# A change to a kernel

A Trainium2 kernel in Tile. Each change is traced through the code before it is run; then its result is given, and at the end why.

## The inputs

From the reference program:

~~~python
kernel_name = 'mk_recurrent_d1_jaxref_r4_487fc5'
def setup_inputs(seed: int=0):
    np.random.seed(seed)
    _w = jnp.asarray
    def _L0_attn_setup():
        import jax, jax.numpy as jnp
        import numpy as np
        HIDDEN = 512
        KEY = 512
        EPS = 1e-05
        key = jax.random.key(seed)
        k1, k2, k3 = jax.random.split(key, 3)
        B, S = (4, 512)
        x = jax.random.normal(k1, (B, S, HIDDEN), dtype=jnp.float32)
        bq = 1.0 / np.sqrt(HIDDEN)
        qkv = jax.random.uniform(k2, (HIDDEN, KEY * 3), minval=-bq, maxval=bq, dtype=jnp.float32)
        bo = 1.0 / np.sqrt(KEY)
        o_proj = jax.random.uniform(k3, (KEY, HIDDEN), minval=-bo, maxval=bo, dtype=jnp.float32)
        gamma = jnp.ones((HIDDEN,), dtype=jnp.float32)
        beta = jnp.zeros((HIDDEN,), dtype=jnp.float32)
        return {'x': x, 'qkv': qkv, 'o_proj': o_proj, 'gamma': gamma, 'beta': beta}
    _L0_attn_in = _L0_attn_setup()
    def _L0_ffn_setup():
        import jax, jax.numpy as jnp
        import numpy as np
        E, TOP_K, D, H = (8, 2, 512, 352)
        B, S = (2, 512)
        key = jax.random.key(seed)
        ks = jax.random.split(key, 8)
        x = jax.random.normal(ks[0], (B, S, D), dtype=jnp.float32)
        gate_w = jax.random.normal(ks[1], (E, D), dtype=jnp.float32) * (1.0 / np.sqrt(D))
        gate_b = jax.random.normal(ks[2], (E,), dtype=jnp.float32) * 0.01
        bias = jnp.zeros((E,), dtype=jnp.float32)
        w1 = jax.random.normal(ks[3], (E, H, D), dtype=jnp.float32) * (1.0 / np.sqrt(D))
        b1 = jax.random.normal(ks[4], (E, H), dtype=jnp.float32) * 0.01
        w2 = jax.random.normal(ks[5], (E, D, H), dtype=jnp.float32) * (1.0 / np.sqrt(H))
        b2 = jax.random.normal(ks[6], (E, D), dtype=jnp.float32) * 0.01
        return {'x': x, 'gate_w': gate_w, 'gate_b': gate_b, 'bias': bias, 'w1': w1, 'b1': b1, 'w2': w2, 'b2': b2}
    _L0_ffn_in = _L0_ffn_setup()
    _d = {'L0_attn_x': _L0_attn_in['x'], 'L0_attn_qkv': _L0_attn_in['qkv'], 'L0_attn_o_proj': _L0_attn_in['o_proj'], 'L0_attn_gamma': _L0_attn_in['gamma'], 'L0_attn_beta': _L0_attn_in['beta'], 'L0_ffn_gate_w': _L0_ffn_in['gate_w'], 'L0_ffn_gate_b': _L0_ffn_in['gate_b'], 'L0_ffn_bias': _L0_ffn_in['bias'], 'L0_ffn_w1': _L0_ffn_in['w1'], 'L0_ffn_b1': _L0_ffn_in['b1'], 'L0_ffn_w2': _L0_ffn_in['w2'], 'L0_ffn_b2': _L0_ffn_in['b2']}
    _x0 = _d['L0_attn_x']
    _d['L0_attn_x'] = jax.random.normal(jax.random.fold_in(jax.random.key(seed), 1), (2, 2048, 512), dtype=_x0.dtype)
    del _x0
    return _d
~~~

## The kernel

This version passes the check below. Parts that the changes do not touch are left out, as marked.

~~~python
import math
from contextlib import ExitStack
import concourse.bass as bass
import concourse.tile as tile
from concourse import mybir
from concourse.bass import ts
from concourse.masks import make_identity
from concourse._compat import with_exitstack
F32 = mybir.dt.float32
BF16 = mybir.dt.bfloat16
I32 = mybir.dt.int32
U16 = mybir.dt.uint16
AF = mybir.ActivationFunctionType
ALU = mybir.AluOpType
AX = mybir.AxisListType
PSUM = bass.MemoryType.PSUM
DRAM = bass.MemoryType.DRAM
P = 128
EPS = 1e-5
HUGE = 3.0e38
@with_exitstack
def gated_attention_moe(
# ... lines 23 to 37 left out
):
    nc = tc.nc
    B, S, D = x.shape
    E, _, H = w1_t.shape
    KEY = o_proj.shape[0]
    NT = B * S // P
    BT = 4
    TB = BT * P
    NB = NT // BT
    NBB = S // TB
    ND = D // P
    NK = KEY // P
    HCH = [(h, min(P, H - h)) for h in range(0, H, P)]
    NH = len(HCH)
    HL = HCH[-1][1]
    HALF = P // 2
    FULL = -((E * (P - 1) - 2 * NT * P) // P)
    NS = -(-((2 * NT * P + E * (HALF - 1)) // HALF) // 2)
    NSP = NS + NS % 2
    NJ = FULL + 2 * (NS - FULL)
    assert HL < P and HL % 32 == 0 and D == 512 and TB == 512
    xb = x.rearrange("b (n p) d -> p (b n) d", p=P)
    ob = out.rearrange("b (n p) d -> p (b n) d", p=P)
    dram = ctx.enter_context(tc.tile_pool(name="dram", bufs=1, space=DRAM))
    ZW = 2 * D + 32
    zu_d = dram.tile([NT * P, ZW], U16, name="zu_d")
    y_d = dram.tile([NS * P, D], F32, name="y_d")
    kt_d = [dram.tile([P, ND, TB], F32, name=f"kt_d{b}") for b in range(NB)]
    qt_d = [dram.tile([P, ND, TB], F32, name=f"qt_d{b}") for b in range(NB)]
    v_d = [dram.tile([P, BT, D], F32, name=f"v_d{b}") for b in range(NB)]
    zu_rows = zu_d.rearrange("(n p) d -> p n d", p=P)
    y_rows = y_d.rearrange("(n p) d -> p n d", p=P)
    const = ctx.enter_context(tc.tile_pool(name="const", bufs=1))
    ident = const.tile([P, P], F32, name="ident")
    make_identity(nc, ident)
    gam = const.tile([P, ND], F32, name="gam")
    bet = const.tile([P, ND], F32, name="bet")
    posi = [const.tile([P, NT], I32, name=f"posi{k}") for k in range(2)]
    share = [const.tile([P, 1, NT], F32, name=f"share{k}") for k in range(2)]
    toki = const.tile([P, NSP], I32, name="toki")
    eidi = const.tile([P, NJ], I32, name="eidi")
    b1sel = const.tile([P, NH, NJ], F32, name="b1sel")
    xscale = const.tile([P, NT], F32, name="xscale")
    xshift = const.tile([P, NT], F32, name="xshift")
    def rstd_of(pool, v, n, tag):
        def small(t):
            return pool.tile([P, BT, n], F32, name=f"{t}_{tag}", tag=f"{t}_{tag}")
# ... lines 85 to 96 left out
    w1p = wp.enter_context(tc.tile_pool(name="w1p", bufs=1))
    w1 = w1p.tile([P, E, ND, H], F32, name="w1")
    stage_a = ExitStack()
    right = lambda st, **k: st.enter_context(tc.tile_pool(side="right", **k))
    psum = lambda st, **k: st.enter_context(tc.tile_pool(space=PSUM, **k))
# ... lines 102 to 105 left out
    wqk = mp.tile([P, ND, D], F32, name="wqk")
    wvo = mp.tile([P, ND, D], F32, name="wvo")
# ... lines 108 to 115 left out
    zus = [zup.tile([P, ZW], U16, name=f"zu_{i}", tag=f"zu_{i}", bufs=1) for i in range(BT)]
# ... lines 117 to 119 left out
    def load(b):
        xt = xp.tile([P, BT, D], F32, name=f"x_{b}", tag="x")
        for t in range(BT):
            nc.sync.dma_start(out=xt[:, t, :], in_=xb[:, b * BT + t, :])
        xin[b] = xt
    GW = P // ND
    gw = const.tile([P, ND, GW], F32, name="gw")
    nc.vector.memset(gw, 0.0)
    b1s = const.tile([P, NH, E], F32, name="b1s")
    nc.vector.memset(b1s, 0.0)
    gb = const.tile([P, E, 1], F32, name="gb")
    gbias = const.tile([P, E, 1], F32, name="gbias")
    def load_small():
        nc.sync.dma_start(out=gam, in_=gamma)
        nc.sync.dma_start(out=bet, in_=beta)
        nc.sync.dma_start(out=gw[:, :, :E], in_=gate_wt.rearrange("(c p) e -> p c e", p=P))
        for c, (h0, hn) in enumerate(HCH):
            nc.sync.dma_start(out=b1s[:hn, c, :], in_=b1_t[h0 : h0 + hn, :])
        nc.sync.dma_start(out=gb[:, :, 0], in_=gate_b.to_broadcast([P, E]))
        nc.sync.dma_start(out=gbias[:, :, 0], in_=gate_bias.to_broadcast([P, E]))
    def load_w1(e):
        nc.sync.dma_start(
            out=w1[:, e, :, :], in_=w1_t[e].rearrange("(c p) h -> p c h", p=P)
        )
    fold_st = ExitStack()
    raw = right(fold_st, name="raw", bufs=1)
    srcs = [qkv_t[i * KEY : (i + 1) * KEY, :] for i in range(3)] + [o_proj]
    parts = [raw.tile([P, NK, D], F32, name=f"w_{i}", tag=f"w_{i}") for i in range(4)]
    def load_raw(c, pair):
        for i, queue in zip(pair, (nc.sync, nc.scalar)):
            queue.dma_start(out=parts[i][:, c, :], in_=srcs[i][ts(c, P), :])
    def fold(dst, lhs, rhs, scale):
        pws = [ps_p.tile([P, D], F32, name=f"pw_{r}", tag="pp") for r in range(ND)]
        for c in range(NK):
            for r in range(ND):
                nc.tensor.matmul(
                    pws[r], lhsT=lhs[:, c, ts(r, P)], rhs=rhs[:, c, :],
                    start=(c == 0), stop=(c == NK - 1),
                )
        for r in range(ND):
            nc.scalar.mul(dst[:, r, :], pws[r], scale)
    sc = const.tile([P, E, NT], F32, name="sc")
    kts, zts, ratios, zs_of, zuts, pgs = {}, {}, {}, {}, {}, {}
    BY_TE = 1
    def norm(b):
        xt = xin.pop(b)
        mv = sm.tile([P, BT, 2], F32, name=f"mv_{b}", tag="mv")
        for t in range(BT):
            st = sm.tile([P, 6], F32, name=f"st_{b}_{t}", tag="st")
            nc.vector.bn_stats(st, xt[:, t, :])
            nc.vector.bn_aggr(mv[:, t, :], st)
        va = sm.tile([P, BT, 2], F32, name=f"va_{b}", tag="va")
        nc.vector.tensor_scalar(va[:, :, 0:1], mv[:, :, 1:2], EPS, None, ALU.add)
        nc.vector.tensor_scalar(
            va[:, :, 1:2], mv[:, :, 1:2], 1.0 + EPS, EPS * EPS, ALU.mult, ALU.add
# ... lines 175 to 177 left out
        for t in range(BT):
            z = zp.tile([P, D], F32, name=f"z_{b}_{t}", tag="z")
# ... lines 180 to 183 left out
        ratio = sm.tile([P, BT, 1], F32, name=f"ratio_{b}", tag="ratio", bufs=4)
# ... lines 185 to 191 left out
        for t in range(BT):
# ... lines 193 to 198 left out
            if b >= BY_TE:
                zuT = zup.tile([P, 2 * ND, P], U16, name=f"zuT_{b}_{t}", tag="zuT", bufs=BT + 2)
# ... lines 201 to 206 left out
    def keys(b):
        zs = zs_of.pop(b)
        zT = ztp.tile([P, ND, TB], F32, name=f"zT_{b}", tag="zT")
        kT = kp.tile([P, ND, TB], F32, name=f"kT_{b}", tag="kT")
        if b < BY_TE:
            for c in range(ND):
                pt = ps_t.tile([P, TB], F32, name=f"pz_{b}_{c}", tag="pt")
                for t in range(BT):
                    nc.tensor.transpose(pt[:, ts(t, P)], zs[t][:, ts(c, P)], ident)
                nc.scalar.copy(zT[:, c, :], pt)
        else:
            for t in range(BT):
                nc.vector.tensor_copy(
                    zT[:, :, ts(t, P)].bitcast(U16).rearrange("p c (t h) -> p c t h", h=2),
                    zuts.pop((b, t)).rearrange("p (h c) t -> p c t h", h=2),
                )
        for c in range(ND):
# ... lines 224 to 229 left out
    def score(b):
        zT = zts.pop(b)
        pg = ps_g.tile([P, TB], F32, name=f"pg_{b}", tag="pg")
        for c in range(ND):
            nc.tensor.matmul(
                pg[c * GW : (c + 1) * GW, :], lhsT=gw[:, c, :], rhs=zT[:, c, :],
                start=True, stop=True,
            )
        pgs[b] = pg
    def sum_scores(b):
        part = zp.tile([P, TB], F32, name=f"part_{b}", tag="part", bufs=1)
        nc.scalar.copy(part, pgs.pop(b))
        pgs[b] = part
    def keep_scores(b):
        part, ratio = pgs.pop(b), ratios.pop(b)
        pgt = ps_g.tile([P, BT, ND, GW], F32, name=f"pgt_{b}", tag="pgt")
        for t in range(BT):
# ... lines 247 to 249 left out
        sums = sm.tile([P, E, BT], F32, name=f"sums_{b}", tag="sums")
# ... lines 251 to 257 left out
    def unit(b, u):
        kT = kts[b]
        po = ps_p.tile([P, TB], F32, name=f"pj_{b}_{u}", tag="pp")
        r = u % ND
        for c in range(ND):
            if u < ND:
# ... lines 264 to 266 left out
                )
            else:
                nc.tensor.matmul(
                    po, lhsT=kT[:, c, ts(r, P)], rhs=wvo[:, c, :],
                    start=(c == 0), stop=(c == ND - 1),
                )
        o = stg.tile([P, TB], F32, name=f"j_{b}_{u}", tag="stg")
        nc.scalar.copy(o, po)
        nc.scalar.dma_start(out=(qt_d if u < ND else v_d)[b][:, r, :], in_=o)
    GROUP = 8
    def route():
        with ExitStack() as rt:
            rp = rt.enter_context(tc.tile_pool(name="rp", bufs=1))
            hot = rt.enter_context(tc.tile_pool(name="hot", bufs=2))
            ps_r = psum(rt, name="ps_r", bufs=1)
            G = [P, E, NT]
            rank = rp.tile(G, F32, name="rank")
            for e in range(E):
                nc.gpsimd.memset(rank[:, e, :], float(E - e))
            tri = rp.tile([P, P], BF16, name="tri")
# ... lines 287 to 291 left out
            ones_b = rp.tile([P, P], BF16, name="ones_b")
            nc.gpsimd.memset(ones_b, 1.0)
            ones = rp.tile([P, E * NT], F32, name="ones")
            nc.gpsimd.memset(ones, 1.0)
            def counting(name, n, step=1, cm=0, dt=F32):
                i = rp.tile([P, n], I32, name=f"{name}_i")
                nc.gpsimd.iota(i, pattern=[[step, n]], base=0, channel_multiplier=cm)
                f = rp.tile([P, n], dt, name=name)
                nc.vector.tensor_copy(f, i)
                return f
            full = counting("full", NT, step=P)
            half_i = rp.tile([P, NJ], I32, name="half_i")
# ... lines 304 to 307 left out
            half = rp.tile([P, NJ], F32, name="half")
# ... lines 309 to 314 left out
            def over_e(dst, src, op):
                nc.vector.tensor_reduce(dst, src.rearrange("p e t -> p t e"), AX.X, op)
            def best(scores, k):
                m = rp.tile([P, 1, NT], F32, name=f"m{k}")
                over_e(m[:, 0, :], scores, ALU.max)
                oh = rp.tile(G, F32, name=f"oh{k}")
                nc.vector.tensor_tensor(oh, scores, m.to_broadcast(G), ALU.is_equal)
                nc.vector.tensor_tensor(oh, oh, rank, ALU.mult)
                w = rp.tile([P, 1, NT], F32, name=f"w{k}")
                over_e(w[:, 0, :], oh, ALU.max)
                nc.vector.tensor_tensor(oh, oh, w.to_broadcast(G), ALU.is_equal)
                return m, oh
            m1, oh1 = best(sc, 1)
            sc2 = rp.tile(G, F32, name="sc2")
            nc.vector.tensor_scalar(sc2, oh1, -2.0, 1.0, ALU.mult, ALU.add)
            nc.vector.tensor_scalar(sc2, sc2, HUGE, None, ALU.mult)
            nc.vector.tensor_tensor(sc2, sc2, sc, ALU.min)
            m2, oh2 = best(sc2, 2)
            ex = rp.tile([P, 1, NT], F32, name="ex")
            nc.vector.tensor_tensor(ex, m2, m1, ALU.subtract)
            nc.scalar.activation(ex, ex, AF.Exp)
            nc.vector.tensor_scalar(share[0], ex, 1.0, None, ALU.add)
            nc.vector.reciprocal(share[0], share[0])
            nc.vector.tensor_tensor(share[1], ex, share[0], ALU.mult)
            chosen = rp.tile(G, BF16, name="chosen")
# ... lines 340 to 342 left out
            cum = ps_r.tile([P, E * NT], F32, name="cum")
            nc.tensor.matmul(cum, lhsT=tri, rhs=flat, start=True, stop=True)
            tot_p = ps_r.tile([P, E * NT], F32, name="tot_p")
            nc.tensor.matmul(tot_p, lhsT=ones_b, rhs=flat, start=True, stop=True)
            tot = rp.tile([P, E * NT], F32, name="tot")
            nc.vector.tensor_copy(tot, tot_p)
            incl = rp.tile(G, F32, name="incl")
# ... lines 350 to 352 left out
            excl = rp.tile(G, F32, name="excl")
# ... lines 354 to 356 left out
            count = rp.tile([P, E, 1], F32, name="count")
# ... lines 358 to 360 left out
            short = rp.tile([P, E, 1], F32, name="short")
            nc.vector.tensor_scalar(short, count, 1.0 - P, None, ALU.add)
            more = rp.tile([P, E, NT], F32, name="more")
            nc.vector.tensor_tensor(
                more, short.to_broadcast(G), full.unsqueeze(1).to_broadcast(G), ALU.is_ge
            )
            halves = rp.tile([P, 2, E, 1], F32, name="halves")
            nc.vector.tensor_reduce(halves[:, 0, :, 0], more, AX.X, ALU.add)
            nc.vector.tensor_scalar(halves[:, 0], halves[:, 0], 2.0, None, ALU.mult)
            rest = rp.tile([P, E, 1], F32, name="rest")
            nc.vector.scalar_tensor_tensor(
                rest, halves[:, 0], -float(HALF), count, ALU.mult, ALU.add
            )
            nc.vector.tensor_scalar(halves[:, 1], rest, 0.0, None, ALU.is_gt)
            nc.vector.scalar_tensor_tensor(
                halves[:, 1], rest, float(HALF), halves[:, 1], ALU.is_gt, ALU.add
            )
            behind = rp.tile([P, 2, E, 1], F32, name="behind")
# ... lines 379 to 382 left out
            first = rp.tile([P, 2, E, 1], F32, name="first")
            nc.vector.tensor_tensor(first, behind, halves, ALU.subtract)
            shift = rp.tile([P, E, 1], F32, name="shift")
# ... lines 386 to 388 left out
            end = rp.tile([P, E, 1], F32, name="end")
            nc.vector.tensor_scalar(end, behind[:, 0], float(HALF), None, ALU.mult)
            jump = rp.tile([P, E, 1], F32, name="jump")
            nc.vector.scalar_tensor_tensor(
# ... lines 393 to 401 left out
            inv_p = ps_r.tile([P, 2, NSP], F32, name="inv_p")
            yield 4
            groups = []
            def invert():
                at, which, k, t0 = groups.pop()
                for i in range(GROUP):
                    nc.tensor.matmul(
                        inv_p, lhsT=at[:, i, :], rhs=which[:, i, :, :],
                        start=(k == 0 and t0 + i == 0), stop=(k == 1 and t0 + i == NT - 1),
                    )
            for k, oh in enumerate((oh1, oh2)):
                nc.vector.tensor_tensor(oh, oh, excl, ALU.mult)
                pos = rp.tile([P, NT], F32, name=f"pos{k}")
                over_e(pos, oh, ALU.add)
                nc.vector.tensor_copy(posi[k], pos)
                parts_i = rp.tile([P, 2, NT], I32, name=f"parts_i{k}")
                nc.vector.tensor_scalar(
                    parts_i[:, 0, :], posi[k], 7, None, ALU.arith_shift_right
                )
                nc.vector.tensor_scalar(parts_i[:, 1, :], posi[k], P - 1, None, ALU.bitwise_and)
                part = rp.tile([P, 2, NT], BF16, name=f"part{k}")
                nc.vector.tensor_copy(part, parts_i)
                for t0 in range(0, NT, GROUP):
                    def along(v, n):
                        return v[:, t0 : t0 + GROUP].unsqueeze(2).to_broadcast([P, GROUP, n])
                    at = hot.tile([P, GROUP, P], BF16, name=f"at_{k}_{t0}", tag="at")
# ... lines 428 to 431 left out
                    mine = hot.tile([P, GROUP, NSP], BF16, name=f"mine_{k}_{t0}", tag="mine")
# ... lines 433 to 436 left out
                    which = hot.tile([P, GROUP, 2, NSP], BF16, name=f"which_{k}_{t0}", tag="which")
# ... lines 438 to 445 left out
            inv = rp.tile([P, 2, NSP], F32, name="inv")
            nc.vector.tensor_copy(inv, inv_p)
            tokf = rp.tile([P, NSP], F32, name="tokf")
# ... lines 449 to 454 left out
            GS = [P, E, NJ]
            ge = rp.tile(GS, F32, name="ge")
            begun = []
            for k in range(2):
# ... lines 459 to 461 left out
                n = rp.tile([P, NJ], F32, name=f"begun{k}")
                over_e(n, ge, ALU.add)
                begun.append(n)
            eid = rp.tile([P, NJ], F32, name="eid")
            nc.vector.scalar_tensor_tensor(eid, begun[1], 0.0, begun[0], ALU.is_equal, ALU.mult)
            nc.vector.tensor_tensor(eid, eid, begun[1], ALU.add)
            nc.vector.tensor_scalar(eid, eid, -1.0, None, ALU.add)
            nc.vector.tensor_copy(eidi, eid)
            for e in range(E):
                nc.vector.tensor_scalar(ge[:, e, :], eid, float(e), None, ALU.is_equal)
            for c in range(NH):
                for e in range(E):
                    if e == 0:
                        nc.vector.tensor_scalar(
                            b1sel[:, c, :], ge[:, e, :], b1s[:, c, e : e + 1], None, ALU.mult
                        )
                    else:
                        nc.vector.scalar_tensor_tensor(
                            b1sel[:, c, :], ge[:, e, :], b1s[:, c, e : e + 1], b1sel[:, c, :],
                            ALU.mult, ALU.add,
                        )
    def both(b):
        score(b)
        sum_scores(b)
    units = [(b, u) for b in range(NB) for u in range(2 * ND)]
    between = {}
    def put(i, f, *args):
        between.setdefault(i, []).append((f, args))
    STEP = 6
    ROUTE = 22
    LAST = len(units) - ROUTE - 1
    put(1, keep_scores, 0)
    for b in range(1, NB):
        at = LAST - 5 - STEP * (NB - 1 - b) if b > 1 else 1
        put(at, keys, b)
        put(at + 3, both, b)
# ... lines 498 to 518 left out
    for i in range(LAST + 1):
        unit(*units.pop(0))
        for f, args in between.pop(i, []):
            f(*args)
    norm_a.close()
    w2p = wp.enter_context(tc.tile_pool(name="w2p", bufs=1, reuse_waits="tile"))
    w2 = w2p.tile([P, E, NH, D], F32, name="w2")
    full_rows = (NH - 1) * P
    def load_w2(e):
        nc.sync.dma_start(
            out=w2[:, e, : NH - 1, :],
            in_=w2_t[e, :full_rows, :].rearrange("(c p) d -> p c d", p=P),
        )
        nc.sync.dma_start(out=w2[:HL, e, NH - 1, :], in_=w2_t[e, full_rows:, :])
        nc.sync.dma_start(out=w2[HL : HL + 1, e, NH - 1, :], in_=b2[e : e + 1, :])
    st = ExitStack()
    xsp = st.enter_context(tc.tile_pool(name="xsp", bufs=6))
    xss = {}
    FIRST = 5
    def gather(i):
        xs = xsp.tile([P, ZW], U16, name=f"xs_{i}", tag="xs")
        nc.gpsimd.indirect_dma_start(
            out=xs, out_offset=None, in_=zu_d,
            in_offset=bass.IndirectOffsetOnAxis(ap=toki[:, i : i + 1], axis=0),
        )
        xss[i] = xs
    w2_left = list(range(E))
    done = LAST
    for n in route():
        for _ in range(n):
            unit(*units.pop(0))
            done += 1
            for f, args in between.pop(done, []):
                f(*args)
            if not between and w2_left:
                load_w2(w2_left.pop(0))
    att = ctx.enter_context(ExitStack())
    aks, aqs, avs = {}, {}, {}
    def fetch(store, pool, src, name, tag):
        def part(b, c):
            if c == 0:
                store[b] = pool().tile([P, src[b].shape[1], src[b].shape[2]], F32, name=f"{name}_{b}", tag=tag)
            nc.sync.dma_start(out=store[b][:, c, :], in_=src[b][:, c, :])
        return part
    def fetch_q(n, c):
        b, t = divmod(seq[2 * n] // 2, BT // 2)
        if c == 0:
            aqs[seq[2 * n] // 2] = qp2.tile([P, ND, 2 * P], F32, name=f"q2_{n}", tag="qT")
        half = slice(c * ND // 2, (c + 1) * ND // 2)
        nc.sync.dma_start(
            out=aqs[seq[2 * n] // 2][:, half, :], in_=qt_d[b][:, half, ts(t, 2 * P)]
        )
    assert B == 2 and NBB == 4
    seq = [t for t in reversed(range(NBB * BT))]
    seq += [NBB * BT + t for t in (6, 7, 0, 1, 4, 5, 2, 3, 8, 9, 10, 11, 12, 13, 14, 15)]
    assert all(seq[s] // 2 == seq[s + 1] // 2 for s in range(0, NT, 2))
    fetch_k = fetch(aks, lambda: kp2, kt_d, "k2", "kT")
    fetch_v = fetch(avs, lambda: vp, v_d, "v2", "v")
    NQ = 3
    early = [(fetch_k, b, c) for b in range(NBB) for c in range(ND)]
    early += [(fetch_q, n, c) for n in range(NQ) for c in range(2)]
    NHU = 4
    DOWN = 3
    xtp = st.enter_context(tc.tile_pool(name="xtp", bufs=2))
    hp = st.enter_context(tc.tile_pool(name="hp", bufs=2))
    yp = st.enter_context(tc.tile_pool(name="yp", bufs=3))
    htp = st.enter_context(tc.tile_pool(name="htp", bufs=1))
    hus = []
    for i in range(NHU):
        hu = htp.tile([P, 2, NH * P], U16, name=f"hu_{i}", tag=f"hu_{i}")
        nc.gpsimd.memset(hu[:, :, H:], 0)
        nc.gpsimd.memset(hu[:, 1, H : H + 1], 0x3F80)
        hus.append(hu)
    xhs, xts, phs, huTs, hts, experts = {}, {}, {}, {}, {}, {}
    def turn(i):
        xh = xtp.tile([P, 2 * ND, P], U16, name=f"xhT_{i}", tag="xhT", bufs=3)
        nc.sync.dma_start_transpose(out=xh, in_=xss[i][:, : 2 * D])
        xhs[i] = xh
    def join(i):
        xT = xtp.tile([P, ND, P], F32, name=f"xT_{i}", tag="xT")
        nc.vector.tensor_copy(
            xT.bitcast(U16).rearrange("p c (t h) -> p c t h", h=2),
            xhs.pop(i).rearrange("p (h c) t -> p c t h", h=2),
        )
        xts[i] = xT
    def places(i):
        if i < FULL:
            return [(slice(0, P), i)]
        return [(slice(k * HALF, (k + 1) * HALF), 2 * i - FULL + k) for k in range(2)]
    def expert(j, engine):
        return nc.values_load(
            eidi[0:1, j : j + 1], engines=[engine], min_val=0, max_val=E - 1,
            skip_runtime_bounds_check_because="a sum of E comparisons, the first of them true, less one",
        )
    def copy_w1(i):
        if i >= FULL:
            ev = expert(places(i)[1][1], mybir.EngineType.Activation)
            nc.scalar.copy(w1c, w1[:, bass.ds(ev, 1), :, :].rearrange("p o c h -> p (o c) h"))
    def copy_w2(i):
        if i >= FULL:
            ev = expert(places(i)[1][1], mybir.EngineType.DVE)
            for rows, c in ((P, slice(0, NH - 1)), (HL + 1, slice(NH - 1, NH))):
                nc.vector.tensor_copy(
                    w2c[:rows, c, :],
                    w2[:rows, bass.ds(ev, 1), c, :].rearrange("p o c d -> p (o c) d"),
                )
    def up(i):
        ev = experts[i] = expert(places(i)[0][1], mybir.EngineType.PE)
        xT = xts.pop(i)
        ph = ps_a.tile([P, TB], F32, name=f"ph_{i}", tag="a")[:, :H]
        for c in range(ND):
# ... lines 630 to 637 left out
    def turn_h(i):
        h = hp.tile([P, H], F32, name=f"h_{i}", tag="h")
        nc.scalar.mul(h, phs.pop(i), xss.pop(i)[:, 2 * D : 2 * D + 2].bitcast(F32))
        hu = hus[i % NHU]
        nc.gpsimd.tensor_copy(
            hu[:, :, :H], h.bitcast(U16).rearrange("p (d h) -> p h d", h=2)
        )
        huT = hp.tile([P, 2 * NH, P], U16, name=f"huT_{i}", tag="huT", bufs=3)
        nc.sync.dma_start_transpose(out=huT, in_=hu.rearrange("p h d -> p (h d)"))
        huTs[i] = huT
    def join_h(i):
        ht = hp.tile([P, NH, P], F32, name=f"ht_{i}", tag="ht", bufs=3)
        nc.vector.tensor_copy(
            ht.bitcast(U16).rearrange("p c (t h) -> p c t h", h=2),
            huTs.pop(i).rearrange("p (h c) t -> p c t h", h=2),
        )
        for c, (h0, hn) in enumerate(HCH):
            for at, j in places(i):
                nc.scalar.activation(
                    ht[:hn, c, at], ht[:hn, c, at], AF.Silu, bias=b1sel[:hn, c, j : j + 1]
                )
        hts[i] = ht
    def down(i):
        ht = hts.pop(i)
        ev = experts.pop(i)
        py = ps_b.tile([P, D], F32, name=f"py_{i}", tag="b")
        for c, (_, hn) in enumerate(HCH):
            k = hn + 1 if c == NH - 1 else hn
            rhs = [w2[:k, bass.ds(ev, 1), c, :].rearrange("p o d -> p (o d)")]
            rhs += [w2c[:k, c, :] for _ in places(i)[1:]]
# ... lines 668 to 673 left out
    def keep_y(i):
        y = yp.tile([P, D], F32, name=f"y_{i}", tag="y")
        nc.vector.tensor_copy(y, pys.pop(i))
        nc.sync.dma_start(out=y_rows[:, i, :], in_=y)
    pys = {}
    def experts_step(i):
        def at(f, k):
            if 0 <= i + k < NS:
                f(i + k)
# ... lines 683 to 692 left out
        at(down, -DOWN)
    widths, scored, halves, turned, sums, gates, outs = {}, {}, {}, {}, {}, {}, {}
    OUT = 4
    def place(s):
        b, t = divmod(seq[s], BT)
        return b, t, b - b % NBB
    def chunk_scores(s, j):
        b, t, first = place(s)
        w = widths[s][j]
        ps = ps_a.tile([P, TB], F32, name=f"ps_{s}_{j}", tag="a")
        for c in range(ND):
            nc.tensor.matmul(
                ps[:, :w], lhsT=aqs[seq[s] // 2][:, c, ts(t % 2, P)], rhs=aks[first + j][:, c, :w],
                start=(c == 0), stop=(c == ND - 1),
            )
        if first + j == b:
            nc.vector.tensor_tensor(ps[:, w - P : w], ps[:, w - P : w], keep, ALU.min)
        nc.vector.tensor_reduce(scored[s][0][:, j : j + 1], ps[:, :w], AX.X, ALU.max)
        scored[s][2].append(ps)
    def begin_scores(s):
        b, t, first = place(s)
        widths[s] = [TB] * (b - first) + [(t + 1) * P]
        mx = sm.tile([P, NBB], F32, name=f"mx_{s}", tag="mx")
        nm = sm.tile([P, 1], F32, name=f"nm_{s}", tag="nm")
        scored[s] = mx, nm, []
    def end_scores(s):
        mx, nm, _ = scored[s]
        nc.vector.tensor_reduce(nm, mx[:, : len(widths[s])], AX.X, ALU.max, negate=True)
    for i in range(-5, 0):
        experts_step(i)
        for _ in range(min(2, len(units) - 1) if i < -1 else len(units)):
            unit(*units.pop(0))
    stage_a.close()
    kp2 = right(att, name="kp2", bufs=NBB)
    qp2 = right(att, name="qp2", bufs=NQ)
    ps_b = psum(att, name="ps_b", bufs=3)
# ... lines 729 to 731 left out
    w1c = wcp.tile([P, ND, H], F32, name="w1c")
    w2c = wcp.tile([P, NH, D], F32, name="w2c")
    keep = sm.tile([P, P], F32, name="keep", tag="keep", bufs=1)
# ... lines 735 to 739 left out
    for i in range(NS):
        experts_step(i)
        if i >= 8 and i % 2 == 0 and early:
            f, b, c = early.pop(0)
            f(b, c)
    begin_scores(0)
    for j in range(len(widths[0])):
        chunk_scores(0, j)
    for i in range(NS, NS + DOWN + 2):
# ... lines 749 to 753 left out
    left = lambda **k: att.enter_context(tc.tile_pool(reuse_waits="tile", **k))
    pp = left(name="pp", bufs=3)
    php = left(name="php", bufs=3)
    tp = left(name="tp", bufs=3)
    vp = left(name="vp2", bufs=NBB)
    cp = left(name="cp", bufs=1)
    op = left(name="op", bufs=2)
    def exponentials(s):
        _, nm, chunks = scored.pop(s)
        rs = sm.tile([P, NBB], F32, name=f"rs_{s}", tag="rs")
        sums[s], halves[s] = rs, []
        for j, w in enumerate(widths[s]):
            pr = pp.tile([P, TB], F32, name=f"pr_{s}_{j}", tag="pr")
            nc.scalar.activation(
                pr[:, :w], chunks[j][:, :w], AF.Exp, bias=nm, accum_out=rs[:, j : j + 1]
            )
            pu = php.tile([P, 2 * TB], U16, name=f"pu_{s}_{j}", tag="pu")
            nc.gpsimd.tensor_copy(
                pu[:, : 2 * w].rearrange("p (h d) -> p h d", h=2),
                pr[:, :w].bitcast(U16).rearrange("p (d h) -> p h d", h=2),
            )
            puT = php.tile([P, 2 * BT, P], U16, name=f"puT_{s}_{j}", tag="puT", bufs=5)
            nc.sync.dma_start_transpose(out=puT[:, : 2 * w // P, :], in_=pu[:, : 2 * w])
            halves[s].append(puT)
    def join_p(s, j):
        w = widths[s][j]
        if j == 0:
            turned[s] = tp.tile([P, NBB * TB], F32, name=f"pT_{s}", tag="pT")
        nc.vector.tensor_copy(
            turned[s][:, j * TB : j * TB + w].bitcast(U16).rearrange("p (i t h) -> p i t h", t=P, h=2),
            halves[s][j][:, : 2 * w // P, :].rearrange("p (h i) t -> p i t h", h=2),
        )
    def values(s):
        po = ps_b.tile([P, D], F32, name=f"po_{s}", tag="b")
        product(po, s, 0, place_keys(s), slice(0, D))
        outs[s] = po
    def place_keys(s):
        return place(s)[1] + 1 + (place(s)[0] - place(s)[2]) * BT
    def product(dst, s, k0, k1, cols, start=True):
        first = place(s)[2]
        for k in range(k0, k1):
            nc.tensor.matmul(
                dst, lhsT=turned[s][:, ts(k, P)], rhs=avs[first + k // BT][:, k % BT, cols],
                start=(start and k == k0), stop=(k == k1 - 1),
            )
    LO, HI = slice(0, D // 2), slice(D // 2, D)
    FAST = (0, 1, 2, 3, 12, 13, 14, 15)
    avts, combos, seven = {}, {}, {}
    def combine_v(b):
        n = 1 if b % NBB == NBB - 1 else 2
        v = avs[b].rearrange("p (i h) d -> p i h d", h=2)[:, :n]
        t = cp.tile([P, n, 4, D // 2], F32, name=f"vT_{b}", tag=f"vT{n}", bufs=(1 if n == 1 else NBB - 1))
        t1, t2, t3, t4 = (t[:, :, i, :] for i in range(4))
        b11, b12, b21, b22 = (v[:, :, h, c] for h in range(2) for c in (LO, HI))
        nc.vector.tensor_tensor(t1, b12, b11, ALU.subtract)
        nc.vector.tensor_tensor(t2, b22, t1, ALU.subtract)
        nc.vector.tensor_tensor(t3, b22, b12, ALU.subtract)
        nc.vector.tensor_tensor(t4, b21, t2, ALU.subtract)
        avts[b] = t
    def combine_p(s):
        m = min(place_keys(s), place_keys(s + 1)) // 2
        assert m < 2 * NBB
        a1, a2 = (
            turned[s + i][:, : 2 * m * P].rearrange("p (k h q) -> p k h q", h=2, q=P)
            for i in range(2)
        )
        a11, a12, a21, a22 = a1[:, :, 0], a1[:, :, 1], a2[:, :, 0], a2[:, :, 1]
        s1, s2, s4 = (
            cp.tile([P, 2 * NBB - 1, P], F32, name=f"s{i}_{s}", tag=f"s{i}")[:, :m] for i in (1, 2, 4)
        )
        nc.vector.tensor_tensor(s1, a21, a22, ALU.add)
        nc.vector.tensor_tensor(a21, a11, a21, ALU.subtract)
        nc.vector.tensor_tensor(s2, s1, a11, ALU.subtract)
        nc.vector.tensor_tensor(s4, a12, s2, ALU.subtract)
        combos[s] = m, a11, a12, a22, s1, s2, a21, s4
    def chain(dst, a, v, stop=True):
        n = a.shape[1]
        for k in range(n):
            nc.tensor.matmul(
                dst, lhsT=a[:, k], rhs=v(k), start=(k == 0), stop=(stop and k == n - 1)
            )
    def vt(s, i):
        return lambda k: avts[place(s)[2] + k // 2][:, k % 2, i, :]
    def raw(s, half, cols):
        return lambda k: avs[place(s)[2] + k // 2][:, 2 * (k % 2) + half, cols]
    def bank(s, name):
        return ps_b.tile([P, D], F32, name=f"{name}_{s}", tag="b")
    def half_d(s, name):
        return cp.tile([P, D // 2], F32, name=f"{name}_{s}", tag=name)
    def add(out, a, b):
        nc.vector.tensor_tensor(out, a, b, ALU.add)
    def values_first(s):
        p16, u2 = bank(s, "p16"), half_d(s, "u2")
        chain(p16[:, LO], combos[s][1], raw(s, 0, LO))
        nc.scalar.copy(u2, p16[:, LO])
        seven[s] = p16, u2
    def values_begin(s):
        _, _, _, _, _, s2, s3, _ = combos[s]
        p16, u2 = seven[s]
        p75, o1, u3 = bank(s, "p75"), op.tile([P, D], F32, name=f"o_{s}", tag="o", bufs=4), half_d(s, "u3")
        chain(p75[:, LO], s3, vt(s, 2))
        chain(p16[:, HI], s2, vt(s, 1))
        nc.scalar.copy(o1[:, LO], u2)
        add(u2, p16[:, HI], u2)
        add(u3, p75[:, LO], u2)
        seven[s] = p75, u2, u3, o1
    def values_end(s):
        m, _, a12, a22, s1, _, _, s4 = combos.pop(s)
        p75, u2, u3, o1 = seven.pop(s)
        o2 = op.tile([P, D], F32, name=f"o_{s + 1}", tag="o", bufs=4)
        k1, k2 = place_keys(s), place_keys(s + 1)
        chain(p75[:, HI], s1, vt(s, 0))
        add(o2[:, HI], p75[:, HI], u3)
        add(u2, p75[:, HI], u2)
        p24 = bank(s, "p24")
        chain(p24[:, LO], a12, raw(s, 1, LO), stop=False)
        product(p24[:, LO], s, 2 * m, k1, LO, start=False)
        add(o1[:, LO], p24[:, LO], o1[:, LO])
        chain(p24[:, HI], a22, vt(s, 3), stop=False)
        product(p24[:, HI], s + 1, 2 * m, k2, LO, start=False)
        add(o2[:, LO], p24[:, HI], u3)
        p03 = bank(s, "p03")
        product(p03[:, LO], s + 1, 2 * m, k2, HI)
        add(o2[:, HI], p03[:, LO], o2[:, HI])
        if s + 1 in AHEAD:
            emit_ahead(s + 1, o2, slice(0, D))
            emit_ahead(s, o1, LO)
        chain(p03[:, HI], s4, raw(s, 1, HI), stop=False)
        product(p03[:, HI], s, 2 * m, k1, HI, start=False)
        add(o1[:, HI], p03[:, HI], u2)
        if s in AHEAD:
            emit_ahead(s, o1, HI)
        outs[s], outs[s + 1] = o1, o2
    def divisor(s):
        ri = sm.tile([P, 1], F32, name=f"ri_{s}", tag="ri")
        nc.vector.tensor_reduce(ri, sums[s][:, : len(widths[s])], AX.X, ALU.add)
        nc.vector.reciprocal(ri, ri)
        sums[s] = ri
    def fetch_inputs(s):
        n = seq[s]
        xt = op.tile([P, D], F32, name=f"xo_{s}", tag="xo", bufs=5)
        nc.sync.dma_start(out=xt, in_=xb[:, n, :])
        gates[s] = [xt]
    rows = {}
    def gather_y(s):
        n = seq[s]
        for k in range(2):
            y = op.tile([P, D], F32, name=f"yg{k}_{s}", tag=f"yg{k}")
            nc.gpsimd.indirect_dma_start(
                out=y, out_offset=None, in_=y_d,
                in_offset=bass.IndirectOffsetOnAxis(ap=posi[k][:, n : n + 1], axis=0),
            )
            rows[s, k] = y
    def gate(s):
        g = op.tile([P, 2, D], F32, name=f"g_{s}", tag="g", bufs=2)
        for i in range(2):
            w = [share[k][:, 0, seq[s + i] : seq[s + i] + 1] for k in range(2)]
            nc.vector.tensor_scalar(g[:, i, :], rows.pop((s + i, 0)), w[0], None, ALU.mult)
            nc.vector.scalar_tensor_tensor(
                g[:, i, :], rows.pop((s + i, 1)), w[1], g[:, i, :], ALU.mult, ALU.add
            )
            gates[s + i].append(g[:, i, :])
        nc.scalar.activation(g, g, AF.Silu)
    def attended(s):
        n = seq[s]
        o = outs[s] if s // 2 in FAST else op.tile([P, D], F32, name=f"o_{s}", tag="o", bufs=4)
        nc.scalar.activation(
            o, outs[s], AF.Identity, scale=sums[s], bias=xshift[:, n : n + 1]
        )
        nc.vector.scalar_tensor_tensor(
            o, gates[s][0], xscale[:, n : n + 1], o, ALU.mult, ALU.add
        )
        outs[s] = o
    def emit(s):
        xt, g = gates.pop(s)
        o = outs.pop(s)
        nc.gpsimd.tensor_tensor(o, o, g, ALU.mult)
        nc.gpsimd.tensor_tensor(o, o, xt, ALU.add)
        nc.sync.dma_start(out=ob[:, seq[s], :], in_=o)
    AHEAD = range(NT - 2, NT)
    def make_ahead(s):
        xt, g = gates[s]
        n = seq[s]
        w = op.tile([P, D], F32, name=f"w_{s}", tag="w", bufs=1)
        nc.vector.tensor_scalar(w, g, xscale[:, n : n + 1], 1.0, ALU.mult, ALU.add)
        nc.vector.tensor_tensor(xt, xt, w, ALU.mult)
        nc.vector.scalar_tensor_tensor(
            xt, g, xshift[:, n : n + 1], xt, ALU.mult, ALU.add
        )
    def emit_ahead(s, o, cols):
        xt, g = gates[s]
        nc.vector.scalar_tensor_tensor(
            o[:, cols], o[:, cols], sums[s], g[:, cols], ALU.mult, ALU.mult
        )
        add(o[:, cols], o[:, cols], xt[:, cols])
        nc.sync.dma_start(out=ob[:, seq[s], cols], in_=o[:, cols])
    K = NBB
    parts_b = [(0, fetch_v, 0), (0, fetch_v, 1), (1, fetch_v, 2), (1, fetch_v, 3),
               (4, fetch_k, K), (6, fetch_v, K), (8, fetch_k, K + 1), (10, fetch_v, K + 1),
               (12, fetch_k, K + 2), (14, fetch_v, K + 2), (16, fetch_k, K + 3), (18, fetch_v, K + 3)]
    parts_b = [(s, f, b, c) for s, f, b in parts_b for c in range(ND)]
    parts_b += [(2 * n - 2 * NQ + 2, fetch_q, n, c) for n in range(NQ, NT // 2) for c in range(2)]
    parts_b.sort(key=lambda part: part[0])
    combine = {1: [0, 1], 2: [2, 3], 21: [K], 22: [K + 1], 23: [K + 2], 25: [K + 3]}
    def fetch_parts(s, most):
        while parts_b and most and parts_b[0][0] <= s:
            _, f, b, c = parts_b.pop(0)
            f(b, c)
            most -= 1
    for s in range(NT + OUT + 2):
        fast = s // 2 - 1 in FAST
        if s < NT and s:
            begin_scores(s)
        if s < 2:
            fetch_parts(s, 2 * ND)
        for k in range(NT):
            if s == (NT if k in AHEAD else k + 2 if k // 2 in FAST else k + 1):
                fetch_inputs(k)
        for k in range(NT):
            if k not in AHEAD:
                wait = 4 - k % 2 if k // 2 in FAST else 3
                if s == k + wait:
                    attended(k)
                if s == k + wait + 1:
                    emit(k)
        late = s - 1 if 0 <= s - 1 < NT else None
        joins = list(range(len(widths[late]))) if late is not None else []
        if fast and s % 2 == 0:
            for j in joins:
                join_p(late, j)
            joins = []
            combine_p(s - 2)
        if s < NT:
            for j in range(len(widths[s])):
                if s:
                    chunk_scores(s, j)
                if joins:
                    join_p(late, joins.pop(0))
        for j in joins:
            join_p(late, j)
        for b in combine.get(s, []):
            combine_v(b)
        if 0 <= s - 1 < NT:
            divisor(s - 1)
        if s < NT:
            if s:
                end_scores(s)
            exponentials(s)
            fetch_parts(s, 4)
        for k in range(0, NT, 2):
            if s == (k + 2 if k in AHEAD else k + 3):
                gate(k)
        for k in range(0, NT, 2):
            if s == k + 1:
                gather_y(k)
                gather_y(k + 1)
        if s == NT:
            for k in AHEAD:
                make_ahead(k)
        if fast:
            if s == NT - 1:
                values_begin(s - 3)
            if s % 2:
                values_end(s - 3)
            else:
                values_first(s - 2)
                if s != NT - 2:
                    values_begin(s - 2)
        elif 0 <= s - 2 < NT:
            values(s - 2)
    att.close()
def _layouts(i):
    import numpy as np
    a = {k: np.asarray(v) for k, v in i.items()}
    cols = lambda v: v.reshape(-1, P).T
    laid = {
        "x": a["L0_attn_x"],
        "qkv_t": a["L0_attn_qkv"].T,
        "o_proj": a["L0_attn_o_proj"],
        "gamma": cols(a["L0_attn_gamma"]),
        "beta": cols(a["L0_attn_beta"]),
        "gate_wt": a["L0_ffn_gate_w"].T,
        "gate_b": a["L0_ffn_gate_b"][None],
        "gate_bias": a["L0_ffn_bias"][None],
        "w1_t": a["L0_ffn_w1"].transpose(0, 2, 1),
        "b1_t": a["L0_ffn_b1"].T,
        "w2_t": a["L0_ffn_w2"].transpose(0, 2, 1),
        "b2": a["L0_ffn_b2"],
    }
    return {k: np.ascontiguousarray(v) for k, v in laid.items()}
def kernel(**inputs):
    import concourse.bacc as _bacc
    from concourse.bass_utils import run_bass_kernel_spmd as _run
    nc = _bacc.Bacc("TRN2", target_bir_lowering=False, num_devices=1)
    arrays, args = {}, []
    for name, a in _layouts(inputs).items():
        arrays[f"in_{name}_dram"] = a
        args.append(
            nc.dram_tensor(
# ... lines 1053 to 1056 left out
    args.append(nc.dram_tensor("out_0_dram", shape, F32, kind="ExternalOutput").ap())
    with tile.TileContext(nc) as tc:
        gated_attention_moe(tc, *args)
    r = _run(nc, [arrays], core_ids=[0])
    return r.results[0]["out_0_dram"]
~~~

## The check

Each version is built for the chip and then run in the instruction-level simulator with its race detector on. The run must end, and the outputs must be finite and agree with the reference within bounds. A version can fail by a data race, a semaphore race, a deadlock, NaN or inf, wrong values, a read of memory that it has not written, or a refusal by the build. The simulator fills memory that was never written with NaN and refuses most reads of bytes that still belong to an earlier tile. Tile gives a tile its slot at its first write; tiles of one tag take their slots in the order in which the code first writes them, while other ready work may be reordered; a deadlock over slots is found when the kernel is built.

## Change 1, to the kernel above

~~~diff
--- before.py
+++ after.py
@@ -570,7 +570,7 @@
         )
     assert B == 2 and NBB == 4
     seq = [t for t in reversed(range(NBB * BT))]
-    seq += [NBB * BT + t for t in (6, 7, 0, 1, 4, 5, 2, 3, 8, 9, 10, 11, 12, 13, 14, 15)]
+    seq += [NBB * BT + t for t in (6, 7, 4, 5, 0, 1, 2, 3, 8, 9, 10, 11, 12, 13, 14, 15)]
     assert all(seq[s] // 2 == seq[s + 1] // 2 for s in range(0, NT, 2))
     fetch_k = fetch(aks, lambda: kp2, kt_d, "k2", "kT")
     fetch_v = fetch(avs, lambda: vp, v_d, "v2", "v")
@@ -842,42 +842,40 @@
         return cp.tile([P, D // 2], F32, name=f"{name}_{s}", tag=name)
     def add(out, a, b):
         nc.vector.tensor_tensor(out, a, b, ALU.add)
-    def values_first(s):
-        p16, u2 = bank(s, "p16"), half_d(s, "u2")
-        chain(p16[:, LO], combos[s][1], raw(s, 0, LO))
-        nc.scalar.copy(u2, p16[:, LO])
-        seven[s] = p16, u2
     def values_begin(s):
-        _, _, _, _, _, s2, s3, _ = combos[s]
-        p16, u2 = seven[s]
-        p75, o1, u3 = bank(s, "p75"), op.tile([P, D], F32, name=f"o_{s}", tag="o", bufs=4), half_d(s, "u3")
-        chain(p75[:, LO], s3, vt(s, 2))
-        chain(p16[:, HI], s2, vt(s, 1))
-        nc.scalar.copy(o1[:, LO], u2)
-        add(u2, p16[:, HI], u2)
-        add(u3, p75[:, LO], u2)
-        seven[s] = p75, u2, u3, o1
-    def values_end(s):
+        _, a11, _, _, _, s2, s3, _ = combos[s]
+        p17, p65 = bank(s, "p17"), bank(s, "p65")
+        u2, u3 = half_d(s, "u2"), half_d(s, "u3")
+        o1 = op.tile([P, D], F32, name=f"o_{s}", tag="o", bufs=4)
+        chain(p17[:, LO], a11, raw(s, 0, LO))
+        chain(p17[:, HI], s3, vt(s, 2))
+        chain(p65[:, LO], s2, vt(s, 1))
+        nc.scalar.copy(o1[:, LO], p17[:, LO])
+        add(u2, p65[:, LO], o1[:, LO])
+        add(u3, p17[:, HI], u2)
+        seven[s] = p65, u2, u3, o1
+    def values_end(s, meanwhile=()):
         m, _, a12, a22, s1, _, _, s4 = combos.pop(s)
-        p75, u2, u3, o1 = seven.pop(s)
+        p65, u2, u3, o1 = seven.pop(s)
         o2 = op.tile([P, D], F32, name=f"o_{s + 1}", tag="o", bufs=4)
         k1, k2 = place_keys(s), place_keys(s + 1)
-        chain(p75[:, HI], s1, vt(s, 0))
-        add(o2[:, HI], p75[:, HI], u3)
-        add(u2, p75[:, HI], u2)
-        p24 = bank(s, "p24")
+        chain(p65[:, HI], s1, vt(s, 0))
+        add(o2[:, HI], p65[:, HI], u3)
+        add(u2, p65[:, HI], u2)
+        p24, p03 = bank(s, "p24"), bank(s, "p03")
         chain(p24[:, LO], a12, raw(s, 1, LO), stop=False)
         product(p24[:, LO], s, 2 * m, k1, LO, start=False)
         add(o1[:, LO], p24[:, LO], o1[:, LO])
+        for f in meanwhile:
+            f()
+        product(p03[:, LO], s + 1, 2 * m, k2, HI)
+        add(o2[:, HI], p03[:, LO], o2[:, HI])
         chain(p24[:, HI], a22, vt(s, 3), stop=False)
         product(p24[:, HI], s + 1, 2 * m, k2, LO, start=False)
         add(o2[:, LO], p24[:, HI], u3)
-        p03 = bank(s, "p03")
-        product(p03[:, LO], s + 1, 2 * m, k2, HI)
-        add(o2[:, HI], p03[:, LO], o2[:, HI])
         if s + 1 in AHEAD:
+            emit_ahead(s, o1, LO)
             emit_ahead(s + 1, o2, slice(0, D))
-            emit_ahead(s, o1, LO)
         chain(p03[:, HI], s4, raw(s, 1, HI), stop=False)
         product(p03[:, HI], s, 2 * m, k1, HI, start=False)
         add(o1[:, HI], p03[:, HI], u2)
@@ -954,7 +952,7 @@
     parts_b = [(s, f, b, c) for s, f, b in parts_b for c in range(ND)]
     parts_b += [(2 * n - 2 * NQ + 2, fetch_q, n, c) for n in range(NQ, NT // 2) for c in range(2)]
     parts_b.sort(key=lambda part: part[0])
-    combine = {1: [0, 1], 2: [2, 3], 21: [K], 22: [K + 1], 23: [K + 2], 25: [K + 3]}
+    combine = {1: [0, 1, 2, 3], 22: [K], 23: [K + 1], 24: [K + 2], 25: [K + 3]}
     def fetch_parts(s, most):
         while parts_b and most and parts_b[0][0] <= s:
             _, f, b, c = parts_b.pop(0)
@@ -964,7 +962,7 @@
         fast = s // 2 - 1 in FAST
         if s < NT and s:
             begin_scores(s)
-        if s < 2:
+        if s == 1:
             fetch_parts(s, 2 * ND)
         for k in range(NT):
             if s == (NT if k in AHEAD else k + 2 if k // 2 in FAST else k + 1):
@@ -976,30 +974,32 @@
                     attended(k)
                 if s == k + wait + 1:
                     emit(k)
-        late = s - 1 if 0 <= s - 1 < NT else None
-        joins = list(range(len(widths[late]))) if late is not None else []
-        if fast and s % 2 == 0:
-            for j in joins:
-                join_p(late, j)
-            joins = []
-            combine_p(s - 2)
+        joins = []
+        if 0 <= s - 1 < NT - 1:
+            joins = [(join_p, s - 1, j) for j in range(len(widths[s - 1]))]
         if s < NT:
             for j in range(len(widths[s])):
+                if fast and s % 2 == 0 and j == len(widths[s]) - 1:
+                    for f, *args in joins:
+                        f(*args)
+                    joins = []
+                    combine_p(s - 2)
                 if s:
                     chunk_scores(s, j)
                 if joins:
-                    join_p(late, joins.pop(0))
-        for j in joins:
-            join_p(late, j)
-        for b in combine.get(s, []):
-            combine_v(b)
+                    f, *args = joins.pop(0)
+                    f(*args)
+        for f, *args in joins:
+            f(*args)
         if 0 <= s - 1 < NT:
             divisor(s - 1)
         if s < NT:
             if s:
                 end_scores(s)
             exponentials(s)
-            fetch_parts(s, 4)
+            fetch_parts(s, 4 if s else 2 * ND)
+            for b in combine.get(s, []):
+                combine_v(b)
         for k in range(0, NT, 2):
             if s == (k + 2 if k in AHEAD else k + 3):
                 gate(k)
@@ -1010,15 +1010,17 @@
         if s == NT:
             for k in AHEAD:
                 make_ahead(k)
-        if fast:
-            if s == NT - 1:
-                values_begin(s - 3)
-            if s % 2:
-                values_end(s - 3)
-            else:
-                values_first(s - 2)
-                if s != NT - 2:
-                    values_begin(s - 2)
+        if fast and s % 2 == 0:
+            if s != NT - 2:
+                values_begin(s - 2)
+        elif fast and s == NT - 1:
+            values_begin(s - 3)
+            values_end(
+                s - 3,
+                [lambda j=j: join_p(s, j) for j in range(len(widths[s]))] + [lambda: combine_p(s - 1)],
+            )
+        elif fast:
+            values_end(s - 3)
         elif 0 <= s - 2 < NT:
             values(s - 2)
     att.close()
~~~

### Trace

1. The diff, hunk by hunk.
 - `seq`: batch 1 runs 6,7,4,5,0,1,2,3 and then 8..15.
 - `values_first` is removed. `values_begin` takes banks p17 and p65, then `u2`, `u3`, `o1`.
 - `values_end` gains `meanwhile`, and `p03` LO moves ahead of `p24` HI. The two `emit_ahead` calls swap.
 - `combine` dict: tables at s=1 and s=22..25.
 - The first `fetch_parts` call runs only at s=1, and s=0 fetches 2*ND at its end.
 - Joins become tuples, and `combine_p` sits before the last chunk. `combine_v` follows the fetches.
 - Dispatch: s=NT-1 runs begin and end for 28, with `join_p(31, j)` and `combine_p(30)` as `meanwhile`.

2. `seq`. NT = 2*2048/128 = 32. The pairs stay pairs: (22,23), (20,21), (16,17), (18,19). The printed assert holds. At s=16 the tile is 22, b=5, so `aks[4]` and `aks[5]` are needed; their parts are emitted from s=4 and s=8. Block 6 is first scored at s=24 and is fetched from s=12. `fetch_q` and `place` both index `seq`, so the query tile follows the new order. Values for s=16 run at s=18 and need v_4 and v_5, emitted from s=6 and s=10. No slot is requested in a different order.

3. Does the new `values_begin` compute the same sums? `combos` holds m, a11, a12, a22, s1, s2, a21, s4, and the unpacking takes a11 at index 1, s2 at 5, s3 (= a21) at 6. Old: P1 = a11·b11, u2 = s2·t2 + P1, u3 = s3·t3 + u2, o1 LO = P1. New: p17 LO = P1, p17 HI = s3·`vt(s, 2)`, p65 LO = s2·`vt(s, 1)`, `add(u2, p65[:, LO], o1[:, LO])`, `add(u3, p17[:, HI], u2)`. These are identical. In `values_end`, p65 HI = s1·t1, as before. `o1[:, LO]` is written by `nc.scalar.copy` before the DVE add reads it. Each DVE instruction has one PSUM input.

4. `has_written` within a bank: `chain(p17[:, HI]...)` starts a group after the LO chain has stopped, so clearing the bank's bits harms no open group. p65 HI starts after p65 LO is complete. In p24 the LO group closes through `product(..., k1, LO, start=False)`. Is that product ever empty? The keys of a pair are 2a+1 and 2a+2, m=a, so 2m is below both k1 and k2: for s=0, keys 16 and 15, m=7; for s=28, keys 13 and 14, m=6. It always has a trip with stop. p03 LO opens and closes before p24 HI opens in another bank. The PE writes and the DVE reads of halves of one bank are in one tile, which Tile orders by bank.

5. Slots of tag "b", bufs=3. s=2: p17_0, p65_0. s=3: p24_0 takes the third, p03_0 takes p17_0's, whose readers (copy, u3 add) are emitted earlier. s=4: p17_2 takes p65_0's and p65_2 takes p24_0's, all readers earlier. s=26: p17_24 and p65_24 follow po_22 and po_23, which `attended` reads at s=25 and at the top of s=26. s=31: four banks for 28, as at s=2 and 3. No cycle.
 Tag "o", bufs=4: o_28 and o_29 at s=31 need o_24 and o_25, emitted out at s=29. o_30 at s=32 needs o_26, emitted out at s=31.

6. V data. At s=0 the end call takes 8 parts, v_0 and v_1. At s=1 the early call takes 8, v_2 and v_3. `combine_v` 0..3 at s=1 therefore finds every `avs[b]` written. `values_begin(0)` at s=2 reads `avts` up to k//2 = 3 with m=7. For batch 1, s=22..25 builds `avts[4..7]`, and the first use is `values_begin(24)` at s=26. The vT2 slots (3) were last read by `values_end(6)` at s=9. Closed by these counts.

7. Joins. s=2: widths[2] has 4 entries. j=0..2 each pop a join; at j=3 the rest run, then `combine_p(0)`, then chunk 3. s=8 (tile 7) has 2 widths, also fine. s=30 combines 28. s=32: `0 <= 31 < 31` is false, so nothing is joined, and no chunk loop runs there; joining 31 and combining 30 happen only through `meanwhile` at s=31. `halves[31]` comes from `exponentials(31)` earlier in that trip, and `turned[30]` from its own joins. `combos[30]` exists before `values_begin(30)` at s=32. The dict key 28 is popped before `meanwhile` runs, and 30 is distinct.

8. The tightest place is `meanwhile` at s=31. Tag "pT" has 3 slots, holding turned 28, 29 and 30. `join_p(31, 0)` first-writes the fourth while `product(p03[:, HI], s, 2 * m, k1, HI...)` still reads turned[28] at k=12, and a22 plus two products still read turned[29]; all of those are later in the code. Likewise `s4`, bufs=1: `combine_p(30)` writes s4_30 while `chain(p03[:, HI], s4, ...)` still reads s4_28. Is there a cycle? The late PE chains need p03's slot (free by step 5), avs, avts and the DVE adds `add(o2[:, HI], p03[:, LO], ...)` and `add(o2[:, LO], p24[:, HI], u3)`. None of these reads turned[31], s4_30 or anything made from them.

9. Those adds stand after the blocked join on the same engine, so strict code order on DVE would lock: join waits for PE, PE's p03 HI waits for the add that reads p03 LO, and the add stands behind the join. Slots, though, are granted at first write, and other ready work may be scheduled ahead. The adds allocate nothing of the tags "pT" or "s4", so they are ready and can pass the join. The PE chains then finish, turned 29 or 28 is released, and the join follows. The dependency graph is acyclic; only the intended overlap shrinks. A residual risk remains in how the scheduler treats a blocked first write.

10. `u2` and `u3` (bufs=1): u2_30 at s=32 follows the last read of u2_28. s1_30 and s2_30 follow reads already emitted. The in-place `a21` for 30 touches turned[31] only, after its joins.

11. `emit_ahead(30, LO)` and `(31)`: divisors 30 and 31 are made at s=31 and s=32, `gate(30)` and `make_ahead` at s=32, and the end call at s=33. o1 LO and o2 are final when emitted, since both o2 halves are added before the calls. The swapped calls write different tiles. `attended(28)` at s=32 sees `outs[28]` from s=31.

12. Lines of `experts_step` and the pool openings are partly left out; the diff adds no tile beyond existing tags and sizes, so space is unchanged. Weighing: the arithmetic, banks and fetches close. The riskiest new access is the first write of turned[31] (with s4_30) ahead of the last reads of turned 28/29, closed by the later adds being ready work that needs no such slot. The expected result is a pass, with a slot deadlock at build as the main alternative.

Verdict before the run: it passes the check (chance of passing: 77 in 100).

### Result

The version deadlocked.

~~~text
DeadlockException: Deadlock detected!
Tile s4_30_6963 (needed by I-6967, InstTensorTensor from kernel.py::827) is waiting for a slot of tag 's4' of pool 'cp' (bufs=1); all of that tag's slots are held by s4_28_6779.
If the tiles on a line above must be live at the same time, raise bufs= for their tag or give some of them another tag.
  line 1060, in kernel: with tile.TileContext(nc) as tc:
~~~

## Trying a fix

The message says that s4_30, first written by combine_p(30), waits for the only slot of tag "s4", held by s4_28. The new `for f in meanwhile:` loop runs combine_p(30) inside values_end(28), before `chain(p03[:, HI], s4, raw(s, 1, HI), stop=False)`, the last reader of s4_28. That chain shares a PSUM tile with p03 LO, so it must follow `add(o2[:, HI], p03[:, LO], o2[:, HI])`, a Vector instruction that also stands behind the blocked write. Step 9 lets that add pass; the likely reading of the run is that it does not, which closes a circle. A repair can put the write after the last read of s4_28. The place after the last p03 HI product also clears the joins, because turned[28] and turned[29] are read by then; a second s4 buffer would cost space and leave turned[31] early.

~~~diff
--- before.py
+++ after.py
@@ -867,6 +867,4 @@
         product(p24[:, LO], s, 2 * m, k1, LO, start=False)
         add(o1[:, LO], p24[:, LO], o1[:, LO])
-        for f in meanwhile:
-            f()
         product(p03[:, LO], s + 1, 2 * m, k2, HI)
         add(o2[:, HI], p03[:, LO], o2[:, HI])
@@ -879,4 +877,6 @@
         chain(p03[:, HI], s4, raw(s, 1, HI), stop=False)
         product(p03[:, HI], s, 2 * m, k1, HI, start=False)
+        for f in meanwhile:
+            f()
         add(o1[:, HI], p03[:, HI], u2)
         if s in AHEAD:
~~~

Every read of s4_28, turned[28] and turned[29] now precedes the joins and combine_p(30), and the adds on which those matrix products wait precede them too, so even strict code order has no circle. The add of o1 HI comes after the joins, but they need nothing from it. Tiles and space stay the same. The remaining risk is a second fault at trips 32 and 33 that the deadlock hid; the bank and slot counts there look closed. Chance of passing: 85 in 100.

The patched version passed the check.

The pass confirms that moving the `meanwhile` loop behind the `p03[:, HI]` product removes the deadlock, on the check only, since the patched version was not run on a chip. It does not show why the scheduler left the add behind the write. The patch cures the fault and keeps the joins inside the end call, but they no longer stand ahead of the later products in the code, only ahead of the last add.

## Why change 1 failed

The rule that decides is that a tile of a tag with `bufs=1` gets its slot only when all accesses of the earlier tile are released; it comes from the message and the stated Tile rules. Before the change, `combine_p(30)` ran at the head of trip 32, after `values_end(28)` of trip 31, so the last reader stood ahead of the new write.

`turned[29]` could be released, because none of its later readers waits for a Vector instruction behind the join.

On a chip. The build stops while the instructions are being ordered, so no program exists and nothing reaches a chip.

The trace in hindsight. Step 8 found the pair and the right order, but it also names `add(o2[:, LO], p24[:, HI], u3)` among the needs of the late chains. None of them waits for that add; the `p03[:, HI]` chain waits only for the add that reads `p03[:, LO]`. Step 9 dismissed it: "The adds allocate nothing of the tags "pT" or "s4", so they are ready and can pass the join" and "The dependency graph is acyclic". It took the general permission to reorder other ready work as holding for this add. The trace had itself written the circle down, though with the join as the blocked write. The circle fits the write of `s4_30`; the join needs only a free slot, and that of `turned[29]` does not depend on that add. Step 12 repeats the error with "closed by the later adds being ready work that needs no such slot".

The printed code showed that `meanwhile` stood between the tile `s4_28` and its reader, with `bufs=1`, so the build depended on that reordering. The patched version puts the readers first and no longer depends on it. Step 9's "turned 29 or 28" is right as far as it goes: in the failing order the last read of 29 stands before that of 28. Steps 3, 4, 6 and 7 recount correctly.

To carry over. When a change pulls a later iteration's first write into the middle of an earlier one, list for each tag, starting with `bufs=1`, the readers of the old tile that still follow in the code. If one of them waits, through a shared PSUM bank as here or through any other dependency, for an instruction queued behind the new write on the same engine, do not count on the scheduler to reorder it where `tc.manual_schedule()` fixes that engine's order.
